# A change to a kernel

A Trainium2 kernel in raw Bass. Each change is traced through the code before it is run; then its result is given, and at the end why.

## The inputs

From the reference program:

~~~python
kernel_name = 'mk_macaron_d1_jaxref_r8_54efab'
_drawn_inputs = setup_inputs
def setup_inputs(seed: int=0):
    np.random.seed(seed)
    _w = jnp.asarray
    def _L0_attn_setup():
        import jax, jax.numpy as jnp
        import numpy as np
        B, S, D, H = (2, 256, 128, 16)
        HD = D // H
        def _rope_cos_sin(seq_len, head_dim, base=10000.0):
            i = jnp.arange(head_dim // 2, dtype=jnp.float32)
            theta = base ** (-2.0 * i / head_dim)
            m = jnp.arange(seq_len, dtype=jnp.float32)
            ang = jnp.outer(m, theta)
            return (jnp.cos(ang), jnp.sin(ang))
        def _apply_rope(x, cos, sin):
            xr = x[..., 0::2]
            xi = x[..., 1::2]
            c = cos[None, :, None, :]
            s = sin[None, :, None, :]
            out_r = xr * c - xi * s
            out_i = xr * s + xi * c
            return jnp.stack([out_r, out_i], axis=-1).reshape(x.shape)
        key = jax.random.key(seed)
        ks = jax.random.split(key, 7)
        sc = 1.0 / np.sqrt(D)
        return {'x': jax.random.normal(ks[0], (B, S, D), dtype=jnp.float32), 'wq_w': jax.random.normal(ks[1], (D, D), dtype=jnp.float32) * sc, 'wq_b': jax.random.normal(ks[2], (D,), dtype=jnp.float32) * 0.01, 'wk_w': jax.random.normal(ks[3], (D, D), dtype=jnp.float32) * sc, 'wk_b': jax.random.normal(ks[4], (D,), dtype=jnp.float32) * 0.01, 'wv_w': jax.random.normal(ks[5], (D, D), dtype=jnp.float32) * sc, 'wv_b': jax.random.normal(ks[6], (D,), dtype=jnp.float32) * 0.01}
    _L0_attn_in = _L0_attn_setup()
    def _L0_ffn_setup():
        import jax, jax.numpy as jnp
        import numpy as np
        key = jax.random.key(seed)
        k1, k2, k3, k4 = jax.random.split(key, 4)
        B, T, M = (4, 256, 128)
        E, F = (16, 512)
        x = jax.random.normal(k1, (B, T, M), dtype=jnp.float32) * 0.02
        Wg = jax.random.normal(k2, (M, E), dtype=jnp.float32) * 0.02
        w1 = jax.random.normal(k3, (E, M, F), dtype=jnp.float32) * 0.02
        w2 = jax.random.normal(k4, (E, F, M), dtype=jnp.float32) * 0.02
        return {'x': x, 'Wg': Wg, 'w1': w1, 'w2': w2}
    _L0_ffn_in = _L0_ffn_setup()
    _d = {'L0_attn_x': _L0_attn_in['x'], 'L0_attn_wq_w': _L0_attn_in['wq_w'], 'L0_attn_wq_b': _L0_attn_in['wq_b'], 'L0_attn_wk_w': _L0_attn_in['wk_w'], 'L0_attn_wk_b': _L0_attn_in['wk_b'], 'L0_attn_wv_w': _L0_attn_in['wv_w'], 'L0_attn_wv_b': _L0_attn_in['wv_b'], 'L0_ffn_Wg': _L0_ffn_in['Wg'], 'L0_ffn_w1': _L0_ffn_in['w1'], 'L0_ffn_w2': _L0_ffn_in['w2']}
    _x0 = _d['L0_attn_x']
    _d['L0_attn_x'] = jax.random.normal(jax.random.fold_in(jax.random.key(seed), 1), (8, 512, 128), dtype=_x0.dtype)
    del _x0
    return _d
def setup_inputs(seed=0):
    import zlib
    import numpy as np
    out = dict(_drawn_inputs(seed))
    spreads = {}
    factors = {'L0_attn_wq_b': 8.0,
     'L0_attn_wk_b': 8.0,
     'L0_attn_wv_b': 5.327,
     'L0_ffn_Wg': 8.0,
     'L0_ffn_w1': 8.0,
     'L0_ffn_w2': 8.0}
    for name, (base, spread) in spreads.items():
        noise = np.random.default_rng([zlib.crc32(name.encode()), seed]).standard_normal(out[name].shape)
        drawn = base * np.exp(spread * noise) if base else spread * noise
        out[name] = jnp.asarray(drawn.astype(out[name].dtype))
    for name, factor in factors.items():
        out[name] = (out[name] * factor).astype(out[name].dtype)
    return out
~~~

## The kernel

This version passes the check below. Parts that the changes do not touch are left out, as marked.

~~~python
from contextlib import ExitStack
import concourse.bass as bass
from concourse import mybir
ALU = mybir.AluOpType
ACT = mybir.ActivationFunctionType
AX = mybir.AxisListType
F32 = mybir.dt.float32
BF16 = mybir.dt.bfloat16
I32 = mybir.dt.int32
U32 = mybir.dt.uint32
P = 128
BATCH, SEQ, D = 8, 512, 128
TOKENS = BATCH * SEQ
TT = SEQ // P
EXPERTS, HID = 16, 512
# ... lines 16 to 19 left out
EPS = 1e-5
NOWHERE = 1 << 20
UNROLL = 4
class Steps:
    def __init__(self, eng, sem, start=0):
        self.eng, self.sem, self.start, self.n = eng, sem, start, 0
    def did(self, instruction):
        instruction.then_inc(self.sem, 1)
        self.n += 1
    def settle(self):
        self.eng.wait_ge(self.sem, self.start + self.n)
ROUTE_STEPS = 15
STAGES = 2
TILES = TOKENS // P
GROUP = 8
GROUPS = TILES // GROUP
TABLE = 2
# ... lines 37 to 47 stand in the diff
ALL_QUADS = BATCH * QUADS
PREPARED = 6
def macaron_block_kernel(nc, x, wq_t, wk_t, wv_t, qk_bias, v_bias, wg, w1, w2, rope, identity, count_mats,
                         expert_iota, token_number, out):
    SCALE = 1.0 / float(HEAD_DIM) ** 0.5
    with ExitStack() as ctx:
        def sb(name, shape, dt):
            return ctx.enter_context(nc.sbuf_tensor(name, shape, dt))
        def sem(name):
            return ctx.enter_context(nc.semaphore(name))
        y_rows = nc.dram_tensor("y_rows", (TOKENS + 1, D), F32).ap()
        slots = nc.dram_tensor("slots", (TOKENS, ROW), F32).ap()
        ident = sb("ident", [P, P], F32)
# ... lines 61 to 74 left out
        minus_half = sb("minus_half", [P, TT], F32)
# ... lines 76 to 80 left out
        first = sb("first", [P, TT], F32)
# ... lines 82 to 105 left out
        weight_of = sb("weight_of", [P, TILES], F32)
# ... lines 107 to 110 left out
        y_row_of = sb("y_row_of", [P, TILES], I32)
# ... lines 112 to 126 left out
        psum = ctx.enter_context(nc.psum_tensor("psum", [P, 8, 512], F32))
        consts_loaded = sem("consts_loaded")
        weights_loaded = sem("weights_loaded")
        w2_loaded = [sem(f"w2_loaded{c}") for c in range(EXPERTS // UNROLL)]
        x_loaded = [sem(f"x_loaded{g}") for g in range(GROUPS)]
        empty_ready = sem("empty_ready")
        slots_cleared = sem("slots_cleared")
        no_row_written = sem("no_row_written")
# ... lines 135 to 154 left out
        weights_ready = sem("weights_ready")
# ... lines 156 to 164 left out
        y_row_ready = sem("y_row_ready")
        slots_gathered = [sem(f"slots_gathered{k}") for k in range(UNROLL)]
        y_written = [sem(f"y_written{k}") for k in range(UNROLL)]
# ... lines 168 to 197 left out
        bias_sb = sb("bias_sb", [P, 4], F32)
        v_bias_sb = sb("v_bias_sb", [P, D], F32)
        rope_sb = sb("rope_sb", [P, 2, SEQ], F32)
        x1_rows = sb("x1_rows", [P, 4, TT, D], F32)
        prep_y = sb("prep_y", [P, 2, TT, D], F32)
        prep_stats = sb("prep_stats", [P, TT, 6], F32)
        prep_moments = sb("prep_moments", [P, TT, 2], F32)
        prep_spread = sb("prep_spread", [P, TT], F32)
        prep_rstd = sb("prep_rstd", [P, TT], F32)
        prep_xn = sb("prep_xn", [P, TT, D], F32)
        prep_xn_t = sb("prep_xn_t", [P, SEQ], F32)
        proj = sb("proj", [P, 4, SEQ], F32)
        turned = sb("turned", [P, 2, SEQ], F32)
        parts = sb("parts", [P, 2, 3, SEQ], BF16)
        v_flat = sb("v_flat", [P, 3, TT, D], F32)
        v_ring = sb("v_ring", [P, QUADS, TT, 4, 32], F32)
        q_ring = sb("q_ring", [P, QUADS, 2, SEQ], BF16)
        k_ring = sb("k_ring", [P, QUADS, 2, SEQ], BF16)
        ident_bf = sb("ident_bf", [P, P], BF16)
        neg_max = sb("neg_max", [P, 2, 2, UNITS], F32)
        shift_rest = sb("shift_rest", [P, 2, UNITS], F32)
        shift_parts = sb("shift_parts", [P, 2, 2, SHIFTS, UNITS], BF16)
        shift_t = sb("shift_t", [2 * SHIFTS * UNITS, P], BF16)
        probs = sb("probs", [P, TT, 4, SEQ], F32)
        out_t = sb("out_t", [P, SEQ], F32)
# ... lines 223 to 225 left out
        x_t = [probs[:, 2, 2 * s:2 * s + 2, :].rearrange("p a c -> p (a c)") for s in range(2)]
        marks = [probs[:, 3, 2 * s:2 * s + 2, :].rearrange("p a c -> p (a c)").bitcast(BF16)
                 .rearrange("p (t c) -> p t c", c=CAP) for s in range(2)]
# ... lines 229 to 234 stand in the diff
        prep_moments_ready = sem("prep_moments_ready")
        prep_rstd_ready = sem("prep_rstd_ready")
        prep_xn_ready = sem("prep_xn_ready")
        v_filled = sem("v_filled")
        ring_cleared = sem("ring_cleared")
        rope_step = sem("rope_step")
        roped = sem("roped")
        first_part_ready = sem("first_part_ready")
        rest_ready = sem("rest_ready")
        second_part_ready = sem("second_part_ready")
        parts_ready = sem("parts_ready")
        parts_written = [sem(f"parts_written{c}") for c in range(2)]
        quad_loaded = [sem(f"quad_loaded{g}") for g in range(QUADS)]
        shift_loaded = sem("shift_loaded")
# ... lines 249 to 253 left out
        shift_kept = sem("shift_kept")
        scores_placed = sem("scores_placed")
        scores_used = sem("scores_used")
        prep_placed = sem("prep_placed")
        prep_kept = sem("prep_kept")
# ... lines 259 to 288 left out
        def invert_group(pool, g):
            pool.wait_ge(all_moments_ready, g + 1)
            nc.gpsimd.tensor_tensor(all_rstd[:, group_tiles(g)], all_spread[:, group_tiles(g)], all_minus_half[:, :],
                                    ALU.pow).then_inc(all_rstd_ready, 1)
# ... lines 293 to 314 left out
        def choose_group(dve, steps, g):
# ... lines 316 to 321 left out
            nc.vector.tensor_tensor(below_of, logits, group_top[:, :].unsqueeze(2).broadcast_to([P, GROUP, EXPERTS]),
                                    ALU.subtract).then_inc(all_below_ready, 1)
# ... lines 324 to 336 left out
        def count_group(pe, g):
            bank, first = 4 + g % 2, GROUP * EXPERTS
            last = 2 * first
# ... lines 340 to 351 left out
        def place_group(dve, steps, g):
            bank, first = 4 + g % 2, GROUP * EXPERTS
# ... lines 354 to 359 left out
            nc.vector.tensor_tensor(carry[:, :], total, carry[:, :], ALU.add).then_inc(carried, 1)
# ... lines 361 to 386 left out
        def weigh_group(dve, g):
            dve.wait_ge(all_exp_ready, g + 1)
            nc.vector.tensor_reduce(group_sum[:, :], group_exp[:, :, :], AX.X, ALU.add).then_inc(sums_read, 1)
# ... lines 390 to 392 left out
            nc.vector.tensor_scalar(weight_of[:, group_tiles(g)], group_sum[:, :], 0.5, None, ALU.mult
                                    ).then_inc(weights_ready, 1)
# ... lines 395 to 404 left out
        def find_y_rows(pool, g):
# ... lines 406 to 410 left out
            nc.gpsimd.tensor_scalar(group_over[:, :], all_loc[:, tiles], float(CAP), float(2 * NO_ROW),
                                    ALU.is_ge, ALU.mult).then_inc(row_step, 1)
            pool.wait_ge(row_step, 4 * g + 2)
            nc.gpsimd.tensor_tensor(group_base[:, :], group_base[:, :], all_loc[:, tiles], ALU.add).then_inc(row_step, 1)
            pool.wait_ge(row_step, 4 * g + 3)
            nc.gpsimd.tensor_tensor(group_base[:, :], group_base[:, :], group_over[:, :], ALU.add).then_inc(row_step, 1)
            pool.wait_ge(row_step, 4 * g + 4)
            nc.gpsimd.tensor_scalar(y_row_of[:, tiles], group_base[:, :], float(NO_ROW), None, ALU.min
                                    ).then_inc(y_row_ready, 1)
# ... lines 420 to 430 left out
        def read_table(dve):
            table = psum[:, 6, 0:ST * TABLE * EXPERTS].rearrange("p (s i e) -> p s i e", s=ST, i=TABLE)
            dve.wait_ge(table_placed, GROUPS)
            nc.vector.tensor_copy(token_tile[:, :, :], table[:, :, 1, :]).then_inc(table_step, 1)
            dve.wait_ge(table_step, 1)
            nc.vector.scalar_tensor_tensor(token_of[:, :, :], token_tile[:, :, :], float(P), table[:, :, 0, :],
                                           ALU.mult, ALU.add).then_inc(table_ready, 1)
# ... lines 438 to 641 left out
        def keep_slots_turned(act, n, k):
            act.wait_ge(slot_xn_t_placed, n + 1)
            nc.scalar.copy(slot_xn_t[:, k % 2, :], psum[:, k % 2, 0:CAP]).then_inc(slot_xn_t_ready, 1)
# ... lines 645 to 650 left out
        def scatter_rows(pool, n):
            k = n % UNROLL
            pool.wait_ge(y_used, n + 1)
            for s in range(ST):
                pool.indirect_dma_start(
# ... lines 656 to 658 left out
                    oob_is_err=False).then_inc(rows_written[k], 16)
        def write_y(sp, n):
            k = n % UNROLL
            sp.wait_ge(y_used, n + 1)
            sp.dma_start(y_rows[n * CAP:(n + 1) * CAP, :].rearrange("(s p) c -> p s c", p=P), new_rows[:, k, :, 0:D]
                         ).then_inc(y_written[k], 16)
# ... lines 665 to 681 left out
        def pool_experts(pool):
            first, last = EXPERTS, 2 * EXPERTS
# ... lines 684 to 689 left out
        def pe_experts(pe, layer):
            first, last = layer * EXPERTS, (layer + 1) * EXPERTS
# ... lines 692 to 698 left out
        def act_experts(act, layer):
            first, last = layer * EXPERTS, (layer + 1) * EXPERTS
# ... lines 701 to 703 left out
            for n in range(first, last):
# ... lines 705 to 710 left out
                if n == 6:
                    act.wait_ge(empty_ready, 4)
                    act.dma_start(y_rows[TOKENS:TOKENS + 1, :], empty[0:1, 0:D]).then_inc(no_row_written, 16)
                    clear_slots(act)
        def dve_experts(dve, layer):
            first, last = layer * EXPERTS, (layer + 1) * EXPERTS
# ... lines 717 to 741 left out
        RING_ORDER = ring_order()
        RING_AT = {item: at for at, item in enumerate(RING_ORDER)}
        def ring_bank(item):
            return 2 + 2 * (RING_AT[item] % 3)
        def wait_ring(pe, item):
            if RING_AT[item] >= 3:
                kind, q, j = RING_ORDER[RING_AT[item] - 3]
                pe.wait_ge(scores_used if kind == "scores" else max_used, q * UNITS + j + 1)
# ... lines 750 to 762 left out
        def bench_order():
# ... lines 764 to 774 left out
            order += [((kind, n), 0) for kind, n in (("sums", ALL_QUADS - 1), ("tokens", BATCH - 1),
                                                     ("logits", BATCH - 1), ("counts", BATCH - 1))]
            return order
        def bench_done(what):
            kind, n = what[:2]
            if kind == "weighed":
                return o_kept, n + 1
            if kind == "shift":
                return shift_kept, n + 1
            if kind == "sums":
                return attended_ready, n + 1
            if kind == "tokens":
                return xn_t_ready, n + 1
            if kind == "logits":
# ... lines 789 to 795 stand in the diff
        def wait_bench(pe, what):
            at = BENCH_ORDER.index((what, BENCH[what])) if (what, BENCH[what]) in BENCH_ORDER else 0
            for earlier, bank in reversed(BENCH_ORDER[:at]):
                if bank == BENCH[what]:
                    pe.wait_ge(*bench_done(earlier))
                    return
        def load_x1(sp, n):
            if n >= 4:
# ... lines 804 to 825 stand in the diff
        def add_first_y(dve, n):
            wait_y(dve, n)
            for t in range(TT):
                i = nc.vector.scalar_tensor_tensor(x1_rows[:, n % 4, t, :], prep_y[:, n % 2, t, :],
# ... lines 830 to 835 stand in the diff
                                    weight_of[:, n * TT:(n + 1) * TT].unsqueeze(2).broadcast_to([P, TT, D]), ALU.mult
                                    ).then_inc(y_weighed, 1)
            pool.wait_ge(y_weighed, n - 1)
            nc.gpsimd.tensor_tensor(x1_rows[:, n % 4, :, :], x1_rows[:, n % 4, :, :], prep_y[:, n % 2, :, :], ALU.add
# ... lines 840 to 869 stand in the diff
            for t in range(TT):
                i = nc.tensor.transpose(psum[:, BENCH["turn", n], t * P:(t + 1) * P], prep_xn[:, t, :], ident[:, :])
            i.then_inc(prep_placed, 1)
        def prep_keep_turned(act, n):
# ... lines 874 to 880 stand in the diff
                             ).then_inc(prep_placed, 1)
        def keep_projection(act, n, c):
            act.wait_ge(prep_placed, n * PREPARED + 2 + c)
            if n > 0:
                act.wait_ge(roped, (n - 1) * 2 + 1 + c // 2)
# ... lines 886 to 892 stand in the diff
                                     wv_sb[:, :], start=True, stop=True)
            i.then_inc(prep_placed, 1)
        def keep_v(act, n):
            act.wait_ge(prep_placed, (n + 1) * PREPARED)
            if n >= 3:
                act.wait_ge(v_filled, (n - 2) * QUADS)
# ... lines 899 to 955 stand in the diff
                v_ring[:, g, :, :, 0:HEAD_DIM],
                v_flat[:, n % 3, :, 32 * g:32 * g + 32].rearrange("p t (h d) -> p t h d", h=4),
                v_bias_sb[:, 32 * g:32 * g + 32].rearrange("p (h d) -> p h d", h=4).unsqueeze(1)
                .broadcast_to([P, TT, 4, HEAD_DIM]), ALU.add).then_inc(v_filled, 1)
        def max_pair(pe, q, j):
            n, g = divmod(q, QUADS)
            pair, tile = divmod(j, TT)
            if j == 0:
                pe.wait_ge(quad_loaded[g], (n + 1) * 64)
            wait_ring(pe, ("max", q, j))
            for par in range(2):
                rows = slice(64 * par, 64 * par + ROWS)
                i = nc.tensor.matmul(psum[:, ring_bank(("max", q, j)) + par, :],
                                     q_ring[rows, g, pair, tile * P:(tile + 1) * P], k_ring[rows, g, pair, :],
                                     start=True, stop=True)
            i.then_inc(max_placed, 1)
        def take_max(dve, q, j):
# ... lines 973 to 975 left out
            dve.wait_ge(max_placed, q * UNITS + j + 1)
            nc.vector.tensor_reduce(neg_max[:, q % 2, :, j], psum[:, bank:bank + 2, :], AX.X, ALU.max,
                                    negate=True).then_inc(max_used, 1)
        def split_shift(pool, q):
            largest, parts_of = neg_max[:, q % 2, :, :], shift_parts[:, q % 2, :, :, :]
            pool.wait_ge(max_used, (q + 1) * UNITS)
# ... lines 982 to 990 left out
            nc.gpsimd.tensor_tensor(parts_of[:, :, 2, :], shift_rest[:, :, :], parts_of[:, :, 1, :], ALU.subtract
                                    ).then_inc(shift_ready, 1)
        def turn_shift(pe, q):
            pe.wait_ge(shift_ready, q + 1)
            wait_bench(pe, ("shift", q))
            nc.tensor.matmul(psum[0:2 * SHIFTS * UNITS, BENCH["shift", q], 0:P],
                             shift_parts[:, q % 2, :, :, :].rearrange("p a i j -> p (a i j)"), ident_bf[:, :],
                             start=True, stop=True).then_inc(shift_placed, 1)
        def keep_shift(act, q):
            act.wait_ge(shift_placed, q + 1)
# ... lines 1001 to 1012 stand in the diff
            if j == 0:
                pe.wait_ge(shift_loaded, (q + 1) * 32)
            wait_ring(pe, ("scores", q, j))
            for par in range(2):
                rows = slice(64 * par, 64 * par + ROWS + SHIFTS)
                i = nc.tensor.matmul(psum[:, ring_bank(("scores", q, j)) + par, :],
                                     k_ring[rows, g, pair, tile * P:(tile + 1) * P], q_ring[rows, g, pair, :],
                                     start=True, stop=True)
            i.then_inc(scores_placed, 1)
        def exponential(act, q, j):
            tile, pair = divmod(j, 2)
            bank = ring_bank(("scores", q, j))
            act.wait_ge(scores_placed, q * UNITS + j + 1)
            nc.scalar.activation(probs[:, tile, 2 * pair:2 * pair + 2, :], psum[:, bank:bank + 2, :], ACT.Exp, scale=SCALE
                                 ).then_inc(scores_used, 1)
        def weigh(pe, q, tile, half):
# ... lines 1029 to 1031 left out
            if half == 0:
                pe.wait_ge(scores_used, q * UNITS + 2 * tile + 2)
            columns = slice(half * (SEQ // 2), (half + 1) * (SEQ // 2))
# ... lines 1035 to 1040 left out
        def keep_sums(act, q):
            act.wait_ge(o_placed, q + 1)
            nc.scalar.copy(out_t[:, :], psum[:, BENCH["weighed", q], :]).then_inc(o_kept, 1)
# ... lines 1044 to 1050 left out
        def divide(dve, q):
# ... lines 1052 to 1056 left out
            if g == 0 and q > 0:
                dve.wait_ge(x2_ready, q // QUADS)
            nc.vector.tensor_tensor(
                attended[:, :, 32 * g:32 * g + 32].rearrange("p t (h d) -> p t h d", h=4), sums[:, :, :, 0:HEAD_DIM],
                weight[:, :, :].unsqueeze(3).broadcast_to([P, TT, 4, HEAD_DIM]), ALU.mult).then_inc(attended_ready, 1)
        def add_residual(eng, unit, b):
            s = b % 2
            eng.wait_ge(attended_ready, (b + 1) * QUADS)
            if b >= 2:
                eng.wait_ge(dispatched[s], 16 * TT * (b // 2))
            if b > 0:
                eng.wait_ge(x2_passed, b * 16)
# ... lines 1069 to 1074 left out
        def pe_batch(pe, b):
            uses = batch_bench(b)
            for g in range(QUADS):
                q = b * QUADS + g
                for j in range(UNITS):
# ... lines 1080 to 1082 left out
                    if (g, j) in uses:
                        kind, n = uses[g, j][:2]
# ... lines 1085 to 1107 left out
        def act_batch(act, b):
            uses = batch_bench(b)
            for g in range(QUADS):
                q = b * QUADS + g
                for j in range(UNITS):
# ... lines 1113 to 1115 left out
                    if (g, j) in uses:
                        kind, n = uses[g, j][:2]
# ... lines 1118 to 1202 left out
        attention_constants = [(wq_sb[:, :, :], wq_t), (wk_sb[:, :, :], wk_t), (wv_sb[:, :], wv_t),
                               (bias_sb[:, :], qk_bias), (v_bias_sb[:, :], v_bias.broadcast_to([P, D])),
                               (rope_sb[:, :, :], rope)]
        def load_x(sp, g):
            for half in range(2):
                first = (2 * g + half) * SEQ
                tiles = slice(g * GROUP + half * TT, g * GROUP + (half + 1) * TT)
# ... lines 1210 to 1220 left out
        def _(sp):
            for g in range(GROUPS):
# ... lines 1223 to 1225 left out
            for n in range(EXPERTS):
                load_w1(sp, n + UNROLL)
                write_y(sp, n)
                if n == 2:
                    for dst, src in attention_constants:
                        sp.dma_start(dst, src).then_inc(weights_loaded, 16)
# ... lines 1232 to 1244 stand in the diff
                sp.wait_ge(dispatched[s], 16 * TT * (BATCH // STAGES))
            for n in range(EXPERTS, EXPERTS + UNROLL):
                load_slots(sp, n)
# ... lines 1248 to 1253 left out
        def _(pool):
            nc.gpsimd.memset(all_minus_half[:, :], -0.5).then_inc(empty_ready, 1)
            nc.gpsimd.memset(minus_half[:, :], -0.5).then_inc(empty_ready, 1)
# ... lines 1257 to 1268 left out
            for g in range(GROUPS):
                fill_table_rhs(pool, g)
            pool.wait_ge(table_ready, 1)
# ... lines 1272 to 1289 stand in the diff
            scatter_tokens(pool, LAST_ROUTED, LAST_ROUTED % 2)
            pool.wait_ge(x2_passed, 16 * BATCH)
            pool_experts(pool)
        @block.vector
        def _(dve):
# ... lines 1295 to 1299 left out
            steps = Steps(dve, group_step)
            measure_group(dve, 0)
            centre_gate(dve)
            for g in range(0, GROUPS, 2):
# ... lines 1304 to 1308 left out
            nc.vector.memset(carry[:, :], 0.0).then_inc(route_step, 1)
            nc.vector.tensor_copy(ident_bf[:, :], ident[:, :])
            nc.vector.memset(k_ring[:, :, :, :], 1.0).then_inc(ring_cleared, 1)
# ... lines 1312 to 1324 stand in the diff
            attend_all(dve, dve_batch)
            divide(dve, LAST_QUAD)
            add_residual(dve, nc.vector, BATCH - 1)
            dve.wait_ge(x2_ready, BATCH)
            s = (BATCH - 1) % 2
            steps = Steps(dve, route_step, route_start(LAST_ROUTED))
            measure(dve, steps, s)
            choose(dve, steps, LAST_ROUTED, BENCH["logits", BATCH - 1])
            route(dve, steps, LAST_ROUTED, s, BENCH["counts", BATCH - 1], BATCH - 1)
            dve_experts(dve, 1)
        @block.scalar
        def _(act):
            for dst, src in routing_constants:
                act.dma_start(dst, src).then_inc(consts_loaded, 16)
            for g in range(GROUPS):
                keep_group(act, g)
# ... lines 1341 to 1352 stand in the diff
            gate_exponentials(act, LAST_ROUTED)
            act_experts(act, 1)
        @block.tensor
        def _(pe):
# ... lines 1357 to 1371 left out
            add_to_table(pe, 1)
            count_group(pe, 3)
            add_to_table(pe, 2)
# ... lines 1375 to 1390 stand in the diff
            for half in range(2):
                weigh(pe, LAST_QUAD, TT - 1, half)
            turn_sums(pe, LAST_QUAD)
            s = (BATCH - 1) % 2
            wait_bench(pe, ("tokens", BATCH - 1))
            turn_tokens(pe, LAST_ROUTED, s, BENCH["tokens", BATCH - 1])
            gate_logits(pe, LAST_ROUTED, s, BENCH["logits", BATCH - 1])
            wait_bench(pe, ("counts", BATCH - 1))
            count_places(pe, LAST_ROUTED, BENCH["counts", BATCH - 1])
            pe_experts(pe, 1)
def kernel(L0_attn_x, L0_attn_wq_w, L0_attn_wq_b, L0_attn_wk_w, L0_attn_wk_b, L0_attn_wv_w, L0_attn_wv_b,
# ... lines 1402 to 1406 left out
    quad, par, feat, pair = np.meshgrid(np.arange(QUADS), np.arange(2), np.arange(HEAD_DIM), np.arange(2),
# ... lines 1408 to 1443 left out
~~~

## The check

Each version is built for the chip and then run in the instruction-level simulator with its race detector on. The run must end, and the outputs must be finite and agree with the reference within bounds. A version can fail by a data race, a semaphore race, a deadlock, NaN or inf, wrong values, a read of memory that it has not written, or a refusal by the build. The simulator fills memory that was never written with NaN and refuses most reads of bytes that still belong to an earlier tile.

## Change 1, to the kernel above

~~~diff
--- before.py
+++ after.py
@@ -37,11 +37,13 @@
 NO_ROW = TOKENS
 HEADS, HEAD_DIM = 16, 8
 QUADS = HEADS // 4
-Q_PARTS = (0, 0, 0, 1, 1, 2)
-K_PARTS = (0, 1, 2, 0, 1, 0)
+Q_PARTS = (0, 0, 0, 1, 2, 1)
+K_PARTS = (1, 2, 0, 0, 0, 1)
 SLOTS = len(Q_PARTS)
-PART_SLOTS = (((0, 2, 1, 0), (3, 4, 1, 1), (5, 5, 1, 2)),
-              ((0, 3, 3, 0), (5, 5, 1, 0), (1, 4, 3, 1), (2, 2, 1, 2)))
+PARTS = 3
+HALF_BANKS = (0, 2)
+PART_SLOTS = (((0, 2, 1), (3, 5, 2), (4, 4, 1)),
+              ((2, 4, 1), (0, 5, 5), (1, 1, 1)))
 ROWS = SLOTS * HEAD_DIM
 SHIFTS = 3
 UNITS = 8
@@ -229,6 +231,13 @@
         qk_rows = nc.dram_tensor("qk_rows", (BATCH, 2, SLOTS, P, SEQ), BF16).ap()
         x1_loaded = [sem(f"x1_loaded{s}") for s in range(4)]
         y_gathered = [sem(f"y_gathered{s}") for s in range(2)]
+        half_gathered = [sem(f"half_gathered{h}") for h in range(2)]
+        half_step = sem("half_step")
+        half_moments_ready = sem("half_moments_ready")
+        half_rstd_ready = sem("half_rstd_ready")
+        sides_rotated = sem("sides_rotated")
+        half_xn_ready = sem("half_xn_ready")
+        half_placed = sem("half_placed")
         x1_ready = sem("x1_ready")
         y_weighed = sem("y_weighed")
         prep_stats_ready = sem("prep_stats_ready")
@@ -789,7 +798,7 @@
                 return below_ready, n + 1
             if kind == "counts":
                 return route_step, route_start(n) + 9
-            return prep_kept, n * PREPARED + {"turn": 1, "project": 2 + what[-1], "v": PREPARED}[kind]
+            return prep_kept, kept_before(n) + {"turn": 1, "project": 2 + what[-1], "v": PREPARED}[kind]
         BENCH_ORDER = bench_order()
         BENCH = dict(BENCH_ORDER)
         BENCH |= {("turn", 0): 2, ("v", 0): 7} | {("project", 0, c): 3 + c for c in range(4)}
@@ -804,22 +813,26 @@
                 sp.wait_ge(x2_ready, n - 3)
             sp.dma_start(x1_rows[:, n % 4, :, :], x[n * SEQ:(n + 1) * SEQ, :].rearrange("(t p) d -> p t d", p=P)
                          ).then_inc(x1_loaded[n % 4], 16)
+        def gather_y_tile(pool, n, t, gathered):
+            pool.indirect_dma_start(
+                out=prep_y[:, n % 2, t, :], out_offset=None, in_=y_rows[:, :],
+                in_offset=bass.IndirectOffsetOnAxis(ap=y_row_of[:, n * TT + t:n * TT + t + 1].bitcast(U32), axis=0),
+                bounds_check=TOKENS, oob_is_err=False).then_inc(gathered, 16)
         def gather_y(pool, n):
-            if n == 0:
-                pool.wait_ge(no_row_written, 16)
-                pool.wait_ge(y_row_ready, GROUPS)
-                for k in range(UNROLL):
-                    pool.wait_ge(y_written[k], 16 * (EXPERTS // UNROLL))
             if n >= 2:
                 pool.wait_ge(x1_ready, n - 1)
             for t in range(TT):
-                pool.indirect_dma_start(
-                    out=prep_y[:, n % 2, t, :], out_offset=None, in_=y_rows[:, :],
-                    in_offset=bass.IndirectOffsetOnAxis(ap=y_row_of[:, n * TT + t:n * TT + t + 1].bitcast(U32), axis=0),
-                    bounds_check=TOKENS, oob_is_err=False).then_inc(y_gathered[n % 2], 16)
+                gather_y_tile(pool, n, t, y_gathered[n % 2])
+        def gather_first_y(pool):
+            pool.wait_ge(no_row_written, 16)
+            pool.wait_ge(y_row_ready, GROUPS)
+            for k in range(UNROLL):
+                pool.wait_ge(y_written[k], 16 * (EXPERTS // UNROLL))
+            for t in range(TT):
+                gather_y_tile(pool, 0, t, half_gathered[t // 2])
         def wait_y(eng, n):
             eng.wait_ge(x1_loaded[n % 4], 16 * (n // 4 + 1))
-            eng.wait_ge(y_gathered[n % 2], 16 * TT * (n // 2 + 1))
+            eng.wait_ge(y_gathered[n % 2], 16 * TT * (n // 2 + n % 2))
             eng.wait_ge(weights_ready, GROUPS)
             if n > 0:
                 eng.wait_ge(x1_ready, n)
@@ -830,6 +843,58 @@
                                                    weight_of[:, n * TT + t:n * TT + t + 1], x1_rows[:, n % 4, t, :],
                                                    ALU.mult, ALU.add)
             i.then_inc(x1_ready, 1)
+        def add_half(dve, h):
+            if h == 0:
+                dve.wait_ge(x1_loaded[0], 16)
+                dve.wait_ge(weights_ready, GROUPS)
+            dve.wait_ge(half_gathered[h], 16 * 2)
+            for t in (2 * h, 2 * h + 1):
+                i = nc.vector.scalar_tensor_tensor(x1_rows[:, 0, t, :], prep_y[:, 0, t, :], weight_of[:, t:t + 1],
+                                                   x1_rows[:, 0, t, :], ALU.mult, ALU.add)
+            return i
+        def measure_half(dve, steps, h):
+            tiles = (2 * h, 2 * h + 1)
+            for t in tiles:
+                i = nc.vector.bn_stats(prep_stats[:, t, :], x1_rows[:, 0, t, :])
+            steps.did(i)
+            steps.settle()
+            for t in tiles:
+                i = nc.vector.bn_aggr(prep_moments[:, t, :], prep_stats[:, t, :])
+            steps.did(i)
+            steps.settle()
+            nc.vector.tensor_scalar(prep_spread[:, 2 * h:2 * h + 2], prep_moments[:, 2 * h:2 * h + 2, 1], EPS, None,
+                                    ALU.add).then_inc(half_moments_ready, 1)
+        def invert_half(pool, h):
+            pool.wait_ge(half_moments_ready, h + 1)
+            nc.gpsimd.tensor_tensor(prep_rstd[:, 2 * h:2 * h + 2], prep_spread[:, 2 * h:2 * h + 2],
+                                    minus_half[:, 0:2], ALU.pow).then_inc(half_rstd_ready, 1)
+        def normalize_half(dve, h):
+            dve.wait_ge(half_rstd_ready, h + 1)
+            for t in (2 * h, 2 * h + 1):
+                i = nc.vector.tensor_scalar(prep_xn[:, t, :], x1_rows[:, 0, t, :], prep_moments[:, t, 0:1],
+                                            prep_rstd[:, t:t + 1], ALU.subtract, ALU.mult)
+            return i
+        def turn_half(pe, h):
+            pe.wait_ge(half_xn_ready, h + 1)
+            for t in (2 * h, 2 * h + 1):
+                i = nc.tensor.transpose(psum[:, HALF_BANKS[h], t * P:(t + 1) * P], prep_xn[:, t, :], ident[:, :])
+            return i
+        def keep_half_turned(act, h):
+            columns = slice(2 * h * P, 2 * (h + 1) * P)
+            if h == 0:
+                act.wait_ge(half_placed, 1)
+            else:
+                act.wait_ge(prep_placed, 1)
+            return nc.scalar.copy(prep_xn_t[:, columns], psum[:, HALF_BANKS[h], columns])
+        def rotate_placed(dve, c, side):
+            at = 2 * c + side
+            dve.wait_ge(prep_placed, 2 + at)
+            nc.vector.scalar_tensor_tensor(proj[:, at, :], psum[:, BENCH["project", 0, at], :], bias_sb[:, at:at + 1],
+                                           rope_sb[:, side, :], ALU.add, ALU.mult).then_inc(sides_rotated, 1)
+        def add_rotated(dve, c):
+            dve.wait_ge(sides_rotated, 2 + 2 * c)
+            nc.vector.tensor_tensor(turned[:, c, :], proj[:, 2 * c, :], proj[:, 2 * c + 1, :], ALU.add
+                                    ).then_inc(roped, 1)
         def add_y(pool, n):
             wait_y(pool, n)
             nc.gpsimd.tensor_tensor(prep_y[:, n % 2, :, :], prep_y[:, n % 2, :, :],
@@ -840,30 +905,30 @@
                                     ).then_inc(x1_ready, 1)
         def prep_measure(dve, n):
             dve.wait_ge(x1_ready, n + 1)
-            if n > 0:
-                dve.wait_ge(prep_xn_ready, n)
+            dve.wait_ge(prep_xn_ready, n)
             for t in range(TT):
                 i = nc.vector.bn_stats(prep_stats[:, t, :], x1_rows[:, n % 4, t, :])
             i.then_inc(prep_stats_ready, 1)
-            dve.wait_ge(prep_stats_ready, n * 2 + 1)
+            dve.wait_ge(prep_stats_ready, n * 2 - 1)
             for t in range(TT):
                 i = nc.vector.bn_aggr(prep_moments[:, t, :], prep_stats[:, t, :])
             i.then_inc(prep_stats_ready, 1)
-            dve.wait_ge(prep_stats_ready, n * 2 + 2)
+            dve.wait_ge(prep_stats_ready, n * 2)
             nc.vector.tensor_scalar(prep_spread[:, :], prep_moments[:, :, 1], EPS, None, ALU.add
                                     ).then_inc(prep_moments_ready, 1)
         def prep_invert(pool, n):
-            pool.wait_ge(prep_moments_ready, n + 1)
+            pool.wait_ge(prep_moments_ready, n)
             nc.gpsimd.tensor_tensor(prep_rstd[:, :], prep_spread[:, :], minus_half[:, :], ALU.pow
                                     ).then_inc(prep_rstd_ready, 1)
         def prep_normalize(eng, unit, n):
-            eng.wait_ge(prep_rstd_ready, n + 1)
-            if n > 0:
-                eng.wait_ge(prep_placed, (n - 1) * PREPARED + 1)
+            eng.wait_ge(prep_rstd_ready, n)
+            eng.wait_ge(prep_placed, (n - 1) * PREPARED + 1)
             for t in range(TT):
                 i = unit.tensor_scalar(prep_xn[:, t, :], x1_rows[:, n % 4, t, :], prep_moments[:, t, 0:1],
                                        prep_rstd[:, t:t + 1], ALU.subtract, ALU.mult)
             i.then_inc(prep_xn_ready, 1)
+        def kept_before(n):
+            return 0 if n == 0 else 2 + (n - 1) * PREPARED
         def prep_turn(pe, n):
             pe.wait_ge(prep_xn_ready, n + 1)
             wait_bench(pe, ("turn", n))
@@ -874,7 +939,7 @@
             act.wait_ge(prep_placed, n * PREPARED + 1)
             nc.scalar.copy(prep_xn_t[:, :], psum[:, BENCH["turn", n], :]).then_inc(prep_kept, 1)
         def project(pe, n, c):
-            pe.wait_ge(prep_kept, n * PREPARED + 1)
+            pe.wait_ge(prep_kept, kept_before(n) + 1)
             wait_bench(pe, ("project", n, c))
             w = (wq_sb, wk_sb)[c // 2][:, c % 2, :]
             nc.tensor.matmul(psum[:, BENCH["project", n, c], :], w, prep_xn_t[:, :], start=True, stop=True
@@ -886,7 +951,7 @@
             nc.scalar.activation(proj[:, c, :], psum[:, BENCH["project", n, c], :], ACT.Identity,
                                  bias=bias_sb[:, c:c + 1]).then_inc(prep_kept, 1)
         def project_v(pe, n):
-            pe.wait_ge(prep_kept, n * PREPARED + 1)
+            pe.wait_ge(prep_kept, kept_before(n) + 1)
             wait_bench(pe, ("v", n))
             for t in range(TT):
                 i = nc.tensor.matmul(psum[:, BENCH["v", n], t * D:(t + 1) * D], prep_xn_t[:, t * P:(t + 1) * P],
@@ -899,57 +964,61 @@
             nc.scalar.copy(v_flat[:, n % 3, :, :], psum[:, BENCH["v", n], :].rearrange("p (t d) -> p t d", t=TT)
                            ).then_inc(prep_kept, 1)
         def rotate(eng, unit, n, c):
-            eng.wait_ge(prep_kept, n * PREPARED + 3 + 2 * c)
+            eng.wait_ge(prep_kept, kept_before(n) + 3 + 2 * c)
             unit.tensor_tensor(proj[:, 2 * c, :], proj[:, 2 * c, :], rope_sb[:, 0, :], ALU.mult)
             unit.tensor_tensor(proj[:, 2 * c + 1, :], proj[:, 2 * c + 1, :], rope_sb[:, 1, :], ALU.mult
                                     ).then_inc(rope_step, 1)
-            eng.wait_ge(rope_step, n * 2 + (c + 1))
+            eng.wait_ge(rope_step, (n - 1) * 2 + (c + 1))
             unit.tensor_tensor(turned[:, c, :], proj[:, 2 * c, :], proj[:, 2 * c + 1, :], ALU.add
                                     ).then_inc(roped, 1)
-        def keep_first_part(eng, unit, n, c):
+        def keep_first_part(eng, copy, n, c):
             eng.wait_ge(roped, n * 2 + (c + 1))
             if n > 0:
-                eng.wait_ge(parts_written[c], n * (16 * len(PART_SLOTS[c])))
-            unit.tensor_copy(parts[:, c, 0, :], turned[:, c, :]).then_inc(first_part_ready, 1)
+                eng.wait_ge(parts_written[c], n * 16 * PARTS)
+            copy(parts[:, c, 0, :], turned[:, c, :]).then_inc(first_part_ready, 1)
         def take_rest(eng, unit, n, c):
             eng.wait_ge(first_part_ready, n * 2 + (c + 1))
             unit.tensor_tensor(turned[:, c, :], turned[:, c, :], parts[:, c, 0, :], ALU.subtract
                                     ).then_inc(rest_ready, 1)
-        def keep_second_part(eng, unit, n, c):
+        def keep_second_part(eng, copy, n, c):
             eng.wait_ge(rest_ready, n * 2 + (c + 1))
-            unit.tensor_copy(parts[:, c, 1, :], turned[:, c, :]).then_inc(second_part_ready, 1)
+            copy(parts[:, c, 1, :], turned[:, c, :]).then_inc(second_part_ready, 1)
         def keep_third_part(eng, unit, n, c):
             eng.wait_ge(second_part_ready, n * 2 + (c + 1))
             unit.tensor_tensor(parts[:, c, 2, :], turned[:, c, :], parts[:, c, 1, :], ALU.subtract
                                     ).then_inc(parts_ready, 1)
         def split(eng, unit, n, c):
-            keep_first_part(eng, unit, n, c)
+            keep_first_part(eng, unit.tensor_copy, n, c)
             take_rest(eng, unit, n, c)
-            keep_second_part(eng, unit, n, c)
+            keep_second_part(eng, unit.tensor_copy, n, c)
             keep_third_part(eng, unit, n, c)
-        def write_parts(sp, n, c):
-            sp.wait_ge(parts_ready, n * 2 + (c + 1))
-            for first, last, step, part in PART_SLOTS[c]:
-                count = (last - first) // step + 1
-                sp.dma_start(qk_rows[n, c, first:last + 1:step, :, :].rearrange("s f t -> f s t"),
-                             parts[:, c, part, :].unsqueeze(1).broadcast_to([P, count, SEQ])
-                             ).then_inc(parts_written[c], 16)
+        def write_part(eng, n, c, part):
+            eng.wait_ge((first_part_ready, second_part_ready, parts_ready)[part], n * 2 + (c + 1))
+            first, last, step = PART_SLOTS[c][part]
+            count = (last - first) // step + 1
+            eng.dma_start(qk_rows[n, c, first:last + 1:step, :, :].rearrange("s f t -> f s t"),
+                          parts[:, c, part, :].unsqueeze(1).broadcast_to([P, count, SEQ])
+                          ).then_inc(parts_written[c], 16)
+        def write_parts(eng, n, c):
+            for part in range(PARTS):
+                write_part(eng, n, c, part)
+        def load_side(eng, q, c):
+            n, g = divmod(q, QUADS)
+            eng.wait_ge(parts_written[c], (n + 1) * 16 * PARTS)
+            if q >= QUADS:
+                eng.wait_ge(scores_placed, (q - QUADS + 1) * UNITS)
+            for par in range(2):
+                ring = (q_ring, k_ring)[c][64 * par:64 * par + ROWS, g, :, :]
+                features = slice(16 * (2 * g + par), 16 * (2 * g + par + 1))
+                eng.dma_start(ring.rearrange("p h s -> p (h s)"),
+                              qk_rows[n, c, :, features, :].rearrange("s (d h) t -> s d (h t)", h=2)
+                              ).then_inc(quad_loaded[g], 16)
         def load_quad(sp, q):
-            n, g = divmod(q, QUADS)
             for c in range(2):
-                sp.wait_ge(parts_written[c], (n + 1) * (16 * len(PART_SLOTS[c])))
-            if q >= QUADS:
-                sp.wait_ge(scores_placed, (q - QUADS + 1) * UNITS)
-            for c in range(2):
-                for par in range(2):
-                    ring = (q_ring, k_ring)[c][64 * par:64 * par + ROWS, g, :, :]
-                    features = slice(16 * (2 * g + par), 16 * (2 * g + par + 1))
-                    sp.dma_start(ring.rearrange("p h s -> p (h s)"),
-                                 qk_rows[n, c, :, features, :].rearrange("s (d h) t -> s d (h t)", h=2)
-                                 ).then_inc(quad_loaded[g], 16)
+                load_side(sp, q, c)
         def fill_v(pool, q):
             n, g = divmod(q, QUADS)
-            pool.wait_ge(prep_kept, (n + 1) * PREPARED)
+            pool.wait_ge(prep_kept, kept_before(n + 1))
             if q >= QUADS:
                 pool.wait_ge(o_placed, q - QUADS + 1)
             nc.gpsimd.tensor_tensor(
@@ -1001,12 +1070,14 @@
             if q > 0:
                 act.wait_ge(shift_loaded, q * 32)
             nc.scalar.copy(shift_t[:, :], psum[0:2 * SHIFTS * UNITS, BENCH["shift", q], 0:P]).then_inc(shift_kept, 1)
+        def load_shift_side(eng, q, par):
+            eng.wait_ge(shift_kept, q + 1)
+            first = 64 * par + ROWS
+            eng.dma_start(q_ring[first:first + SHIFTS, q % QUADS, :, :],
+                          shift_t[par * SHIFTS * UNITS:(par + 1) * SHIFTS * UNITS, :]).then_inc(shift_loaded, 16)
         def load_shift(sp, q):
-            sp.wait_ge(shift_kept, q + 1)
             for par in range(2):
-                first = 64 * par + ROWS
-                sp.dma_start(q_ring[first:first + SHIFTS, q % QUADS, :, :],
-                             shift_t[par * SHIFTS * UNITS:(par + 1) * SHIFTS * UNITS, :]).then_inc(shift_loaded, 16)
+                load_shift_side(sp, q, par)
         def score_pair(pe, q, j):
             g = q % QUADS
             tile, pair = divmod(j, 2)
@@ -1232,13 +1303,13 @@
                 if n in (4, 6, 8):
                     load_x1(sp, n // 2 - 2)
             sp.wait_ge(ring_cleared, 2)
-            for c in range(2):
-                write_parts(sp, 0, c)
-            for q in range(3):
+            write_parts(sp, 0, 0)
+            load_side(sp, 0, 0)
+            for q in (1, 2):
                 load_quad(sp, q)
-            for c in range(2):
-                write_parts(sp, 1, c)
-            load_shift(sp, 0)
+            load_shift_side(sp, 0, 0)
+            write_parts(sp, 1, 0)
+            write_parts(sp, 1, 1)
             attend_all(sp, sp_batch)
             pass_x2(sp, BATCH - 1)
             for s in range(STAGES):
@@ -1272,18 +1343,23 @@
             pool_first_experts(pool)
             pool.wait_ge(slots_cleared, 16)
             pool.wait_ge(weights_loaded, 16 * len(attention_constants))
-            for n in range(2):
-                gather_y(pool, n)
-                prep_invert(pool, n)
+            gather_first_y(pool)
+            for h in range(2):
+                invert_half(pool, h)
+            gather_y(pool, 1)
+            prep_invert(pool, 1)
             gather_y(pool, 2)
-            pool.wait_ge(parts_ready, 2)
-            for c in range(2):
-                rotate(pool, nc.gpsimd, 1, c)
-                split(pool, nc.gpsimd, 1, c)
-            add_y(pool, 2)
             for q in range(QUADS):
                 fill_v(pool, q)
+            rotate(pool, nc.gpsimd, 1, 0)
+            keep_first_part(pool, nc.gpsimd.tensor_copy, 1, 0)
+            take_rest(pool, nc.gpsimd, 1, 0)
             split_shift(pool, 0)
+            keep_second_part(pool, nc.gpsimd.tensor_copy, 1, 0)
+            keep_third_part(pool, nc.gpsimd, 1, 0)
+            rotate(pool, nc.gpsimd, 1, 1)
+            split(pool, nc.gpsimd, 1, 1)
+            add_y(pool, 2)
             attend_all(pool, pool_batch)
             invert_deviation(pool, LAST_ROUTED, LAST_ROUTED % 2)
             scale_logits(pool, LAST_ROUTED, LAST_ROUTED % 2)
@@ -1312,13 +1388,27 @@
             nc.vector.memset(v_ring[:, :, :, :, HEAD_DIM:HEAD_DIM + 1], 1.0)
             nc.vector.memset(v_ring[:, :, :, :, HEAD_DIM + 1:], 0.0).then_inc(ring_cleared, 1)
             dve_experts(dve, 0)
-            for n in range(2):
-                add_first_y(dve, n)
-                prep_measure(dve, n)
-                prep_normalize(dve, nc.vector, n)
-            for c in range(2):
-                rotate(dve, nc.vector, 0, c)
-                split(dve, nc.vector, 0, c)
+            steps = Steps(dve, half_step)
+            for h in range(2):
+                i = add_half(dve, h)
+                steps.did(i)
+                steps.settle()
+                measure_half(dve, steps, h)
+            normalize_half(dve, 0).then_inc(half_xn_ready, 1)
+            normalize_half(dve, 1).then_inc(half_xn_ready, 1)
+            dve.wait_ge(weights_loaded, 16 * len(attention_constants))
+            rotate_placed(dve, 0, 0)
+            rotate_placed(dve, 0, 1)
+            add_rotated(dve, 0)
+            rotate_placed(dve, 1, 0)
+            take_rest(dve, nc.vector, 0, 0)
+            rotate_placed(dve, 1, 1)
+            keep_third_part(dve, nc.vector, 0, 0)
+            add_rotated(dve, 1)
+            split(dve, nc.vector, 0, 1)
+            add_first_y(dve, 1)
+            prep_measure(dve, 1)
+            prep_normalize(dve, nc.vector, 1)
             for q in range(2):
                 for j in range(UNITS):
                     take_max(dve, q, j)
@@ -1341,12 +1431,20 @@
                 load_w2(act, g)
             act_experts(act, 0)
             act.wait_ge(weights_loaded, 16 * len(attention_constants))
-            for n in range(2):
-                prep_keep_turned(act, n)
-                for c in range(4):
-                    keep_projection(act, n, c)
-                keep_v(act, n)
+            keep_half_turned(act, 0)
+            keep_half_turned(act, 1).then_inc(prep_kept, 1)
+            keep_first_part(act, nc.scalar.copy, 0, 0)
+            keep_second_part(act, nc.scalar.copy, 0, 0)
+            keep_v(act, 0)
+            act.wait_ge(ring_cleared, 2)
+            write_parts(act, 0, 1)
+            load_side(act, 0, 1)
+            prep_keep_turned(act, 1)
+            for c in range(4):
+                keep_projection(act, 1, c)
+            keep_v(act, 1)
             keep_shift(act, 0)
+            load_shift_side(act, 0, 1)
             attend_all(act, act_batch)
             keep_sums(act, LAST_QUAD)
             keep_turned(act, LAST_ROUTED, (BATCH - 1) % 2, BENCH["tokens", BATCH - 1])
@@ -1375,16 +1473,22 @@
             add_to_table(pe, 3)
             pe_experts(pe, 0)
             pe.wait_ge(weights_loaded, 16 * len(attention_constants))
-            for n in range(2):
-                prep_turn(pe, n)
-                for c in range(4):
-                    project(pe, n, c)
-                project_v(pe, n)
+            turn_half(pe, 0).then_inc(half_placed, 1)
+            turn_half(pe, 1).then_inc(prep_placed, 1)
+            for c in range(4):
+                project(pe, 0, c)
+            project_v(pe, 0)
             pe.wait_ge(ring_cleared, 2)
-            pe.wait_ge(prep_kept, PREPARED)
+            pe.wait_ge(prep_kept, kept_before(1))
+            pe.wait_ge(sides_rotated, 4)
+            prep_turn(pe, 1)
             for q in range(2):
                 for j in range(UNITS):
                     max_pair(pe, q, j)
+                    if (q, j) in ((0, 2), (0, 3), (0, 4), (0, 5)):
+                        project(pe, 1, j - 2)
+                    if (q, j) == (0, 6):
+                        project_v(pe, 1)
                     if (q, j) == (1, 1):
                         turn_shift(pe, 0)
             attend_all(pe, pe_batch)
~~~

### Trace

1. The diff, in order.
   - Constants: new `Q_PARTS`, `K_PARTS`, `PARTS`, `HALF_BANKS`, and `PART_SLOTS` reduced to three entries a side.
   - Semaphores: seven names added for the half-batch path (`half_gathered` is a pair).
   - `bench_done`: uses `kept_before(n)`.
   - Gathers: `gather_y_tile` and `gather_first_y` are new; the `y_gathered` threshold becomes `16*TT*(n//2 + n%2)`.
   - New helpers: `add_half`, `measure_half`, `invert_half`, `normalize_half`, `turn_half`, `keep_half_turned`, `rotate_placed`, `add_rotated`.
   - `prep_measure`, `prep_invert`, `prep_normalize`, `project`, `project_v`, `rotate`, `fill_v`: thresholds shifted.
   - Part writing, `load_side`, `load_shift_side`: split into pieces so that ACT shares the work with SP; part keeping takes a `copy` argument so that ACT shares it with DVE.
   - SP, Pool, DVE, ACT and PE bodies: batch 0 takes the new path, batch 1 the old helpers.

2. Slots. Q is 0,0,0,1,2,1; `(0,2,1)` gives slots 0,1,2, `(3,5,2)` gives 3,5, `(4,4,1)` gives 4. K is 1,2,0,0,0,1; `(2,4,1)` gives 2,3,4, `(0,5,5)` gives 0,5, `(1,1,1)` gives 1. The products are 0-1, 0-2, 0-0, 1-0, 2-0, 1-1, the same six as before. Each side issues three DMAs, so 48 per batch matches `16 * PARTS`.

3. Gathers. Batch 0 puts two 16s on each `half_gathered[h]`, and `add_half` waits for 32, the full count. `y_gathered[1]` for n=1 needs 64*(0+1)=64, from four DMAs. `y_gathered[0]` for n=2 needs 64*1=64, correct now that batch 0 has left it. For n=3 it is 64*2=128. These agree.

4. Kept counts. For n=0, ACT increments `prep_kept` at the second half turn (1) and in `keep_v` (2). `kept_before(1)=2`; batch 1 then yields turn 3, projections 4 to 7, v 8, and `kept_before(2)=8`. `rotate` for n=1, c=0 waits for 5, after projections 0 and 1. `prep_placed` still gets six for n=0: one turn, four projections, one v.

5. Batch 0 on DVE. Are same-engine reads settled? `add_half` is followed by `steps.did(i)` and `steps.settle()`, as are stats and aggregates. The spread passes to Pool by `half_moments_ready` and returns by `half_rstd_ready`. `normalize_half` thus reads settled moments and x1 rows. The Trainium skill's vector-engine page says that queue order alone does not protect a same-engine read after write; here the waits stand.

6. PE and ACT on batch 0. `turn_half(pe,0)` writes bank 0 columns 0:256, `turn_half(pe,1)` bank 2 columns 256:512; ACT reads each after `half_placed` 1 and `prep_placed` 1. Different banks, so reading half 0 cannot collide with writing half 1. Projections go to banks 3 to 6, and `rotate_placed` waits `prep_placed` 2 to 5. It has one PSUM tensor and one SBUF tensor, which is legal.

7. Parts on two engines. ACT's first copy raises `first_part_ready` to 1 after `roped` 1; DVE's `take_rest(0,0)` waits for it before the later `split(0,1)` can increment again. `rest_ready` 1 releases ACT's second copy, and `keep_third_part` waits `second_part_ready` 1. The shared counters therefore have ordered increments.

8. The next DVE lines are `add_first_y(dve, 1)`, `prep_measure(dve, 1)`, `prep_normalize(dve, 1)`. `add_first_y` starts with `wait_y(dve, 1)`, which holds the kept lines `if n > 0: eng.wait_ge(x1_ready, n)`, so DVE needs `x1_ready >= 1`. Who supplies that 1? Before the change it was `add_first_y(dve, 0)`, through `i.then_inc(x1_ready, 1)`. Now batch 0 goes through `add_half`, which returns `i`, and the caller does only `steps.did(i)`, on `half_step`. Neither `measure_half` nor `normalize_half` touches `x1_ready`.

9. Can another instruction raise it? The printed increments of `x1_ready` are in `add_first_y` and `add_y`. `add_first_y(dve, 1)` is the instruction sequence standing behind the wait. Pool's `add_y(pool, 2)` begins with `wait_y(pool, 2)`, which needs `x1_ready >= 2`. The old thresholds, `n + 1` in `prep_measure` with one increment per batch, leave no room for a further increment in unseen lines: an earlier one would let `prep_measure(0)` pass early. So `x1_ready` stays at 0 and DVE stops there.

10. The same gap shows on `prep_xn_ready`. `prep_measure(dve, 1)` waits for `prep_xn_ready >= 1` and `prep_turn(pe, 1)` for 2. Batch 0 normalizes onto `half_xn_ready` only, so the only early increment is `prep_normalize(dve, 1)`, behind the wait for 1. Even with `x1_ready` supplied, DVE would stop at this second wait.

11. Who else stops? Pool, after `invert_half` twice and `gather_y(pool, 1)`, waits in `prep_invert(1)` for `prep_moments_ready >= 1`, which only DVE's `prep_measure(1)` raises. PE waits in `prep_turn(1)`. ACT finishes its K writes and `load_side(act, 0, 1)`, then waits in `prep_keep_turned(1)` for `prep_placed` 7. SP reaches `load_shift_side(sp, 0, 0)` and waits for `shift_kept` 1. No engine is left to move.

12. Might a race come sooner? Pool's dropped `pool.wait_ge(parts_ready, 2)` would matter for `roped`, but `rotate(1,0)` lies behind batch 1's projections, which lie behind DVE's normalize, itself after `split(0,1)`; it is ordered and never reached. SP's and ACT's loads both count on `quad_loaded[0]`, and its reader asks for the full 64. Bank 0 is first rewritten after all `y_written` counts, hence after the experts' uses. Nothing in the printed part before the stop is unordered.

13. Forecast: the fault in step 8 holds on every schedule, since no reachable instruction increments `x1_ready` from 0, and step 10 adds a second certain block. The run should stop with all five engines waiting, before any output is compared.

Verdict before the run: it deadlocks (chance of passing: 3 in 100).

### Result

The version deadlocked.

~~~text
DeadlockException: Deadlock detected!
simulate(): machine quiescent with 39 timeline(s) still parked — deadlock:
  core 0 I-160: parked on SemWait { wait: SyncWait { sync_type: semaphore, id: 229, ant_name: Some("shift_kept"), wait_mode: sem_ge_imm, wait_value: Some(1), wait_reg: None }, receive_overhead_ns: 0 }
  core 0 I-2541: parked on SemWait { wait: SyncWait { sync_type: semaphore, id: 203, ant_name: Some("x1_ready"), wait_mode: sem_ge_imm, wait_value: Some(1), wait_reg: None }, receive_overhead_ns: 7 }
  core 0 I-4083: parked on SemWait { wait: SyncWait { sync_type: semaphore, id: 232, ant_name: Some("prep_placed"), wait_mode: sem_ge_imm, wait_value: Some(7), wait_reg: None }, receive_overhead_ns: 8 }
  core 0 I-5552: parked on SemWait { wait: SyncWait { sync_type: semaphore, id: 208, ant_name: Some("prep_xn_ready"), wait_mode: sem_ge_imm, wait_value: Some(2), wait_reg: None }, receive_overhead_ns: 29 }
[cut]
~~~

## Trying a fix

Steps 8 and 10 found it: DVE is parked on `x1_ready` 1 and PE on `prep_xn_ready` 2; `prep_placed` 7 and `shift_kept` 1 follow (step 11). The list is cut. Batch 0's second add and second normalize must supply one increment each; later thresholds already count them.

~~~diff
--- before.py
+++ after.py
@@ -876,5 +876,5 @@
             return i
         def turn_half(pe, h):
-            pe.wait_ge(half_xn_ready, h + 1)
+            pe.wait_ge((half_xn_ready, prep_xn_ready)[h], 1)
             for t in (2 * h, 2 * h + 1):
                 i = nc.tensor.transpose(psum[:, HALF_BANKS[h], t * P:(t + 1) * P], prep_xn[:, t, :], ident[:, :])
@@ -1392,9 +1392,13 @@
             for h in range(2):
                 i = add_half(dve, h)
-                steps.did(i)
-                steps.settle()
+                if h == 0:
+                    steps.did(i)
+                    steps.settle()
+                else:
+                    i.then_inc(x1_ready, 1)
+                    dve.wait_ge(x1_ready, 1)
                 measure_half(dve, steps, h)
             normalize_half(dve, 0).then_inc(half_xn_ready, 1)
-            normalize_half(dve, 1).then_inc(half_xn_ready, 1)
+            normalize_half(dve, 1).then_inc(prep_xn_ready, 1)
             dve.wait_ge(weights_loaded, 16 * len(attention_constants))
             rotate_placed(dve, 0, 0)
~~~

Batch 0 now raises `x1_ready` and `prep_xn_ready` to 1, so `add_first_y(dve, 1)` and `prep_measure(dve, 1)` proceed and batch 1 supplies the second counts. `turn_half` takes half 1 from `prep_xn_ready`, and the second add stays settled by its own wait. The remaining risk is a race or bank-order fault in the batch 1 path that the deadlock hid, chiefly where left-out schedules interleave projections with maxima. Chance of passing: 84 in 100.

The patched version passed the check.

The pass bears out that both missing counts sufficed, and the race and bank-order fault that the forecast feared did not show; the patched version was not run on a chip. This is a cure: two increments move to other semaphores, each wait follows its own, and no order or overlap is lost. DVE's second block rests on the code. No further place to mend shows in the printed lines.

## Why change 1 failed

The deciding rule comes from the code: a threshold must be reachable by increments that are not queued behind the wait for it. Before the change, batch 0 ran through `add_first_y(dve, 0)` and `prep_normalize(dve, nc.vector, 0)`, which gave the first count of both semaphores. A chip would hang too, since the Trainium skill's page on debugging hangs lists unsatisfiable semaphore waits as a cause (not run).

The trace in hindsight. The forecast of a deadlock was right, by the real cause. Step 8 decided it. Step 9 excluded other sources partly by inference about left-out lines; the message settles that doubt for the failing run. Step 11's counts for SP and ACT and step 10's for PE appear in the message. The Pool wait on `prep_moments_ready` is not among the printed entries, so it remains likely. Step 10's second fault follows from the printed code.

To carry over. When one batch of a pipeline is moved to its own helpers and semaphores, list every semaphore that the old helpers raised for it and recount each remaining wait of the later batches against the increments left.
